# A change to a kernel

A Trainium2 kernel in raw Bass. Each change is traced through the code before it is run; then its result is given, and at the end why.

## The inputs

From the reference program:

~~~python
kernel_name = 'mk_flamingo_gated_d1_seqx_r4_d9bd2f'
~~~

The reference program's inputs, by name, type and shape:

~~~text
x: float32 [4, 1024, 256]
ctx_768: float32 [4, 154, 192]
g_xattn: float32 [1]
g_ffn: float32 [1]
L0_xattn_Wq: float32 [256, 1024]
L0_xattn_Wk: float32 [192, 1024]
L0_xattn_Wv: float32 [192, 1024]
L0_xattn_Wo: float32 [1024, 256]
L0_xattn_bo: float32 [256]
L0_ffn_up: float32 [8, 512, 256]
L0_ffn_gate: float32 [8, 512, 256]
L0_ffn_down: float32 [8, 256, 512]
L0_ffn_router: float32 [8, 256]
L0_ffn_w_up_s: float32 [512, 256]
L0_ffn_w_gate_s: float32 [512, 256]
L0_ffn_w_down_s: float32 [256, 512]
~~~

## The kernel

This version passes the check below. Parts that the changes do not touch are left out, as marked.

~~~python
from contextlib import ExitStack
import concourse.bass as bass
from concourse import mybir
P = 128
ALU = mybir.AluOpType
ACT = mybir.ActivationFunctionType
F32 = mybir.dt.float32
F32R = mybir.dt.float32r
I32 = mybir.dt.int32
BF16 = mybir.dt.bfloat16
AX_X = mybir.AxisListType.X
EPS = 1e-5
TILES = 4
BLK = TILES * P
def first(n):
    return isinstance(n, int) and n == 0
def attention(nc, x, ctxT, g_xattn, Wq, Wk, Wv, Wo, bo, x1_dram, xn2_dram):
    B, Nq, D = x.shape
# ... lines 19 to 23 left out
    NC = D // P
    KP = DC // 2
    PK = 2 * KEYS
    NB = B * Nq // BLK
# ... lines 28 to 31 left out
    with ExitStack() as ctx:
        def sb(name, shape, dt=F32):
            return ctx.enter_context(nc.sbuf_tensor(name, shape, dt))
        def sem(name):
            return ctx.enter_context(nc.semaphore(name))
# ... lines 37 to 51 left out
        xT = [sb(f"xT_{s}", [P, NC, BLK], F32R) for s in ("hi", "lo")]
# ... lines 53 to 55 left out
        tg = sb("tg", [P, 1])
# ... lines 57 to 62 left out
        ps = ctx.enter_context(nc.psum_tensor("ps", [P, 8, 512], F32))
# ... lines 64 to 73 left out
        w_in = [sem(f"w{i}_in") for i in range(5)]
        ident0 = sem("ident0"); ident_done = sem("ident_done"); zeroed = sem("zeroed")
        w_hi = sem("w_hi"); w_lo = sem("w_lo")
        gate_in = sem("gate_in"); tg_done = sem("tg_done"); tbo_done = sem("tbo_done")
        cx_in = sem("cx_in"); cx_hi = sem("cx_hi"); cx_lo = sem("cx_lo")
        kv_done = sem("kv_done"); kv_hi = sem("kv_hi"); kv_lo = sem("kv_lo")
        x_in = sem("x_in"); ln1 = sem("ln1"); xn_done = sem("xn_done"); xb_done = sem("xb_done")
        xt_done = sem("xt_done"); xt_hi = sem("xt_hi"); xt_lo = sem("xt_lo")
        q_done = sem("q_done"); q_hi = sem("q_hi"); q_lo = sem("q_lo")
        s_done = sem("s_done"); max_done = sem("max_done"); exp_done = sem("exp_done")
        rden_done = sem("rden_done"); p_done = sem("p_done")
        t_done = sem("t_done"); pt_hi = sem("pt_hi"); pt_lo = sem("pt_lo")
        pv_done = sem("pv_done"); o_hi = sem("o_hi"); o_lo = sem("o_lo")
        wo_done = sem("wo_done"); x1_done = sem("x1_done"); ln2 = sem("ln2"); xn2_done = sem("xn2_done")
        x1_out = sem("x1_out"); xn2_out = sem("xn2_out")
        chain = sem("chain"); pool_go = sem("pool_go"); dve_go = sem("dve_go")
        xb = x.rearrange("b (k t p) c -> (b k) p t c", t=TILES, p=P)
        x1b = x1_dram.rearrange("(n t p) c -> n p t c", t=TILES, p=P)
        xn2b = xn2_dram.rearrange("(n t p) c -> n p t c", t=TILES, p=P)
# ... lines 93 to 95 left out
        def _(sp):
            def load_ctx(b):
                sp.wait_ge(cx_lo, b + 1)
                sp.dma_start(cx_raw[:, :, 0:KEYS], cxb[b]).then_inc(cx_in, 16)
                sp.dma_start(cx_raw[:, :, KEYS:KEYS + MID], cxb[b, :, :, KA:KEYS]).then_inc(cx_in, 16)
                sp.dma_start(cx_raw[:, :, KEYS + MID:KEYS + P], cxb[b, :, :, 0:MID]).then_inc(cx_in, 16)
            def load_weight(i):
                w, _, p, m, stage = WEIGHTS[i]
                sp.dma_start(stage[0:p].rearrange("p (k n) -> p k n", k=m),
                             w.rearrange("(k p) n -> p k n", p=p)).then_inc(w_in[i], 16)
            sp.sem_inc(cx_lo, 1)
            load_weight(0)
            load_ctx(0)
            sp.dma_start(xw[:, 0], xb[0]).then_inc(x_in, 16)
            sp.dma_start(gate[:, :], g_xattn.rearrange("(a b) -> a b", a=1).broadcast_to([P, 1])).then_inc(gate_in, 16)
            sp.dma_start(tbo[:, :], bo.rearrange("(a b) -> a b", a=1).broadcast_to([P, D])).then_inc(gate_in, 16)
            load_weight(1)
            for i, before in ((2, 1), (3, 2), (4, 4)):
                sp.wait_ge(w_lo, before)
                load_weight(i)
            sp.wait_ge(w_lo, 5)
            def block_io(n, k, more):
                if more:
                    sp.wait_ge(x1_out, 16 * n + 1)
                    sp.dma_start(xw[:, 1 - k], xb[n + 1]).then_inc(x_in, 16)
                sp.wait_ge(x1_done, 4 * n + 8)
                sp.dma_start(x1b[n], xw[:, k]).then_inc(x1_out, 16)
                sp.wait_ge(xn2_done, n + 2)
                sp.dma_start(xn2b[n], xn).then_inc(xn2_out, 16)
            sp.sem_inc(x1_out, 1)
# ... lines 126 to 131 left out
            sp.wait_ge(x1_out, 16 * NB + 1)
            sp.wait_ge(xn2_out, 16 * NB + 1)
        @block.gpsimd
        def _(pool):
            pool.sem_inc(xn2_out, 1)
            pool.sem_inc(xn_done, 1)
            pool.sem_inc(xn2_done, 1)
            pool.memset(ident[:, :], 0.0).then_inc(ident0, 1)
            pool.wait_ge(ident0, 1)
            pool.affine_select(out=ident[:, :], in_=ident[:, :], compare_op=ALU.not_equal, fill=1.0,
                               base=0, pattern=[[-1, P]], channel_multiplier=1).then_inc(ident_done, 1)
# ... lines 143 to 145 left out
            def apply_ln1(n, k):
                pool.wait_ge(ln1, n + 1)
                pool.wait_ge(xn2_out, 16 * (n - 1) + 1 if not first(n) else 1)
                pool.sem_inc(pool_go, 1)
                for t in range(TILES):
                    pool.tensor_scalar(xn[:, t, :], xw[:, k, t, :], sc[0][:, 3, t:t + 1], sc[0][:, 4, t:t + 1],
                                       ALU.mult, ALU.add).then_inc(xn_done, 1)
            def add_bias(n, k):
                pool.wait_ge(xn_done, 4 * n + 5)
                pool.tensor_tensor(xw[:, k], xw[:, k], tbo[:, :].unsqueeze(1).broadcast_to([P, TILES, D]),
                                   ALU.add).then_inc(xb_done, 1)
            def apply_ln2(n, k, last):
# ... lines 158 to 160 left out
                pool.sem_inc(pool_go, 1)
# ... lines 162 to 165 left out
            def normalise(n, p):
                pool.wait_ge(rden_done, 8 * n + p + 1)
                pool.tensor_tensor(prob[:, p % 3].rearrange("p t (h k) -> p (t h) k", h=2),
                                   prob[:, p % 3].rearrange("p t (h k) -> p (t h) k", h=2),
                                   rden[:, p % 3].rearrange("p t h -> p (t h)").unsqueeze(2)
                                   .broadcast_to([P, 2 * TILES, KEYS]), ALU.mult).then_inc(p_done, 1)
# ... lines 172 to 178 left out
            def blk(n, k, last):
                for p in range(3, PAIRS):
                    normalise(n, p)
                    if p == 5 and not last:
                        apply_ln1(n + 1, 1 - k)
                    if p == 6 and not last:
                        add_bias(n + 1, 1 - k)
                if not last:
                    for p in range(3):
                        normalise(n + 1, p)
                apply_ln2(n, k, last)
# ... lines 190 to 195 left out
        def _(act):
            act.sem_inc(exp_done, 4)
            def weight_high(i):
                _, w, p, m, stage = WEIGHTS[i]
                act.wait_ge(w_in[i], 16)
                act.copy(w[0][:, :, :].rearrange("p k n -> p (k n)"), stage[0:p]).then_inc(w_hi, 1)
            def xt_high(n, c):
                act.wait_ge(xt_done, 2 * n + c + 1)
                act.copy(xT[0][:, c, :], ps[:, BQ, :]).then_inc(xt_hi, 1)
            def q_high(n, p):
                act.wait_ge(q_done, 8 * n + p + 1)
                act.copy(qT[0][:, p % 4, :], ps[:, BQ, :]).then_inc(q_hi, 1)
# ... lines 208 to 216 left out
            def pt_high(n, p, c):
                act.wait_ge(t_done, 3 * (8 * n + p) + c + 5)
                act.copy(pT[0][0:CH[c][1], c, :], ps[0:CH[c][1], BT + (3 * p + c) % 2, :]).then_inc(pt_hi, 1)
            def o_high(n, p):
                act.wait_ge(pv_done, 8 * n + p + 1)
                act.copy(oT[0][:, p, :], ps[:, BV, :]).then_inc(o_hi, 1)
            def cx_high(b):
                act.wait_ge(kv_done, 8 * b + 1)
                act.wait_ge(cx_in, 48 * b + 48)
                act.copy(cx[0][:, :, :], cx_raw[:, :, :]).then_inc(cx_hi, 1)
# ... lines 227 to 233 left out
            def v_high(b, j):
                r, c = V_PARTS[j]
                act.wait_ge(kv_done, 8 * b + j + 6)
                act.copy(vst[0][r, :, c], ps[r, BT + j, :].rearrange("p (a d) -> p a d", d=DH)).then_inc(kv_hi, 1)
# ... lines 238 to 270 left out
            def blk(n, b, k, last):
                for p in range(2, PAIRS):
                    step(n, b, k, p, last)
                if last:
                    o_high(n, 7)
                    return
                exps(n + 1, 0, 3)
                o_high(n, 7)
                exps(n + 1, 1, 0)
                q_high(n + 1, 2)
                exps(n + 1, 1, 1)
                q_high(n + 1, 3)
                exps(n + 1, 1, 2)
                if k == 1:
                    for j in range(4):
                        v_high(b + 1, j)
                for p in range(2):
                    step(n + 1, b + k, 1 - k, p, False)
# ... lines 289 to 291 left out
            act.activation(tg[:, :], gate[:, :], ACT.Tanh).then_inc(tg_done, 1)
# ... lines 293 to 318 left out
        def _(dve):
            def low(out, src, hi, done):
                dve.tensor_tensor(out, src, hi.bitcast(F32), ALU.subtract).then_inc(done, 1)
            dve.sem_inc(x1_done, 4)
            dve.sem_inc(o_lo, 1)
            dve.sem_inc(pt_lo, 2)
            def weight_low(i):
                _, w, p, m, stage = WEIGHTS[i]
                dve.wait_ge(w_hi, i + 1)
                low(w[1][:, :, :].rearrange("p k n -> p (k n)"), stage[0:p],
                    w[0][:, :, :].rearrange("p k n -> p (k n)"), w_lo)
# ... lines 330 to 332 left out
            def scale_link(which, base, i, done):
                v, m, s = mv[which][:, :, 1], mv[which][:, :, 0], sc[which]
                dve.wait_ge(chain, base + i + 1)
                step_, kind = divmod(i - 3, 3)
                if i == 0:
                    dve.sem_inc(dve_go, 1)
# ... lines 339 to 409 left out
            def residual(n, k, t):
# ... lines 411 to 413 left out
                dve.scalar_tensor_tensor(xw[:, k, t, :], ps[:, BT + t, 0:D], tg[:, 0:1], xw[:, k, t, :],
                                         ALU.mult, ALU.add).then_inc(x1_done, 1)
# ... lines 416 to 469 left out
            def blk(n, b, k, last):
                for p in range(2, PAIRS):
                    step(n, b, k, p, last)
                if last:
                    o_low(n, 7)
                    for t in range(TILES):
                        residual(n, k, t)
                    dve.sem_inc(chain, STAT)
                    for t in range(TILES):
                        x1_stats(n, k, t)
                    for i in range(LINKS):
                        x1_link(n, i)
                    return
                maxima(n + 1, 1, 0)
                recip(n + 1, 0)
                o_low(n, 7)
                q_low(n + 1, 2)
                residual(n, k, 0)
                maxima(n + 1, 1, 1)
                q_low(n + 1, 3)
                residual(n, k, 1)
                maxima(n + 1, 1, 2)
                residual(n, k, 2)
                maxima(n + 1, 1, 3)
                residual(n, k, 3)
                if k == 1:
                    for j in range(4):
                        v_low(b + 1, j)
                for p in range(2):
                    step(n + 1, b + k, 1 - k, p, False)
# ... lines 500 to 505 left out
            dve.sem_inc(chain, STAT)
            dve.wait_ge(tg_done, 1)
            dve.tensor_scalar(tbo[:, :], tbo[:, :], tg[:, 0:1], None, ALU.mult).then_inc(tbo_done, 1)
# ... lines 509 to 535 left out
        def _(pe):
# ... lines 537 to 557 left out
            def project_q(n, b, k, p):
# ... lines 559 to 566 left out
                mm3(ps[:, BQ, :], [(cut(wq, ALLP, c, slice(p * P, (p + 1) * P)), cut(xT, ALLP, c, ALLP))
                                   for c in range(NC)], True, True).then_inc(q_done, 1)
# ... lines 569 to 668 left out
            def blk(n, b, k, last):
                nxt = (n + 1, b + k, 1 - k)
                for p in range(2, PAIRS):
                    step(n, b, k, p, last)
                values(n, b, k, 7, 1)
                if not last:
                    scores(*nxt, 1, 0)
                values(n, b, k, 7, 2)
                if not last:
                    project_q(*nxt, 2)
                out_proj(n, 0, last)
                for t in range(1, TILES):
                    if not last:
                        scores(*nxt, 1, t)
                    if t == 1 and not last:
                        project_q(*nxt, 3)
                    out_proj(n, t, last)
                if last:
                    return
                if k == 1:
                    for j in range(4):
                        project_v(b + 1, j, n)
                for p in range(2):
                    step(*nxt, p, False)
            pe.sem_inc(kv_done, 1)
            pe.sem_inc(t_done, 4)
# ... lines 695 to 713 left out
            with pe.Fori(0, B - 1) as b:
                blk(2 * b, b, 0, False)
                blk(2 * b + 1, b, 1, False)
            blk(NB - 2, B - 1, 0, False)
            blk(NB - 1, B - 1, 1, True)
def feed_forward(nc, comb, x1_dram, g_ffn, gateT, upT, downT, routerT, gate_sT, up_sT, down_sT, out):
    T, D2 = comb.shape
    D = D2 // 2
    E, _, H = gateT.shape
    NC, HC = D // P, H // P
    NT = T // P
    NB = T // BLK
    ST = NT + E - 1
    SC = ST + 3
    EW = 3 * H * NC
    OOB = float(2 * T)
    assert HC * D == NC * H and NC == 2 and NT * E <= 256 and SC % 2 == 0
    with ExitStack() as outer:
        W = outer.enter_context(nc.sbuf_tensor("W", [P, E * EW], F32))
        Wv = W[:, :].rearrange("p (e w) -> p e w", e=E)
        ident = outer.enter_context(nc.sbuf_tensor("ident2", [P, P], F32))
        tg = outer.enter_context(nc.sbuf_tensor("tg2", [P, 1], F32))
        slot_token = outer.enter_context(nc.sbuf_tensor("slot_token", [P, SC], I32))
        tile_expert = outer.enter_context(nc.sbuf_tensor("tile_expert", [P, SC], I32))
        shared_and_route(nc, comb, x1_dram, g_ffn, gateT, upT, downT, routerT, gate_sT, up_sT, down_sT,
                         Wv, ident, tg, slot_token, tile_expert, OOB)
        routed_experts(nc, comb, W, ident, tg, slot_token, tile_expert, out, E, EW, H, T, ST)
def shared_and_route(nc, comb, x1_dram, g_ffn, gateT, upT, downT, routerT, gate_sT, up_sT, down_sT,
                     Wv, ident, tg, slot_token, tile_expert, OOB):
    T, D = comb.shape[0], comb.shape[1] // 2
    E, _, H = gateT.shape
    NC, HC, NT, NB = D // P, H // P, T // P, T // BLK
    SC = slot_token.shape[1]
    with ExitStack() as ctx:
        def sb(name, shape, dt=F32):
            return ctx.enter_context(nc.sbuf_tensor(name, shape, dt))
        def sem(name):
            return ctx.enter_context(nc.semaphore(name))
        xT = sb("xT_all", [P, NC, T])
        wg = [sb(f"wg_{s}", [P, NC, H], F32R) for s in ("hi", "lo")]
        wu = [sb(f"wu_{s}", [P, NC, H], F32R) for s in ("hi", "lo")]
        wd = [sb(f"wd_{s}", [P, HC, D], F32R) for s in ("hi", "lo")]
        xs = [sb(f"xs_{s}", [P, 2, NC, BLK], F32R) for s in ("hi", "lo")]
# ... lines 757 to 765 stand in the diff
        stage = Wv[:, E - 1, :]
        rT = sb("rT", [P, NC, E])
        rTs = [sb(f"rT_{s}", [P, NC, E], F32R) for s in ("hi", "lo")]
        gate = sb("gate2", [P, 1])
        before = sb("before", [P, P], BF16)
        ones = sb("ones", [P, P], BF16)
        count = sb("count", [P, P])
        upto = sb("upto", [P, E, E])
        token1 = sb("token1", [P, 1])
        desc = sb("desc", [P, E])
        c128 = sb("c128", [P, NT])
# ... lines 777 to 785 stand in the diff
        first = sb("first", [P, E])
        slot = sb("slot", [P, NT])
        sloti = sb("sloti", [P, 3, NT], I32)
        slotf = sb("slotf", [P, 2, NT])
# ... lines 790 to 800 stand in the diff
        h_hi = sem("h_hi"); h_lo = sem("h_lo"); y_done = sem("y_done"); base_done = sem("base_done")
        x1_in = [sem(f"x1_in{k}") for k in range(2)]; base_out = [sem(f"base_out{k}") for k in range(2)]; go = sem("go2"); routed = sem("routed")
        xn2b = comb[:, 0:D].rearrange("(n t p) c -> n p t c", t=TILES, p=P)
# ... lines 804 to 815 stand in the diff
            with sp.Fori(0, NB // 2 - 1) as i:
                for k in range(2):
                    sp.wait_ge(xt_ps, 4 * i + 2 * k + 2)
                    sp.dma_start(xl[:, k], xn2b[2 * i + k + 2]).then_inc(xl_in[k], 16)
            def base_io(i, k, more):
                sp.wait_ge(base_done, 8 * i + 4 * k + 8)
                sp.dma_start(baseb[2 * i + k], base[:, k]).then_inc(base_out[k], 16)
# ... lines 823 to 831 stand in the diff
            for k in range(2):
                base_io(NB // 2 - 1, k, False)
            for k in range(2):
# ... lines 835 to 841 stand in the diff
            pool.memset(upto[:, :, :], 1.0).then_inc(go, 1)
            pool.memset(ones[:, :], 1.0).then_inc(consts, 1)
            pool.memset(onehot[:, :, :], 0.0).then_inc(consts, 1)
            pool.iota(count[:, :], pattern=[[1, P]], base=0, channel_multiplier=0,
                      allow_small_or_imprecise_dtypes=True).then_inc(consts, 1)
            pool.iota(token1[:, :], pattern=[[0, 1]], base=1, channel_multiplier=1,
                      allow_small_or_imprecise_dtypes=True).then_inc(consts, 1)
            pool.wait_ge(go, 3)
            pool.affine_select(out=ident[:, :], in_=ident[:, :], compare_op=ALU.not_equal, fill=1.0,
                               base=0, pattern=[[-1, P]], channel_multiplier=1).then_inc(consts, 1)
            pool.affine_select(out=before[:, :], in_=before[:, :], compare_op=ALU.is_gt, fill=0.0,
# ... lines 853 to 873 stand in the diff
                                   ALU.subtract).then_inc(h_lo, 1)
# ... lines 875 to 895 stand in the diff
                act.wait_ge(gu_done, 4 * n + j + 1)
                act.activation(sg[:, j % 2, :], ps[:, 2 * (j % 2), :], ACT.Silu).then_inc(silu_done, 1)
# ... lines 898 to 907 stand in the diff
            def blk(n, k, last):
                silu(n, 2)
                high(n, 2)
                if not last:
                    x_high(n + 1, 1 - k)
                silu(n, 3)
                high(n, 3)
                if not last:
# ... lines 916 to 922 stand in the diff
            blk(NB - 1, 1, True)
        @block.vector
        def _(dve):
            links = [0]
            def link(i):
                links[0] += 1
                i.then_inc(link_s, 1)
                dve.wait_ge(link_s, links[0])
            dve.sem_inc(base_done, 4)
            dve.wait_ge(rt_in, 16)
# ... lines 933 to 953 stand in the diff
            link(dve.tensor_scalar(c128[:, :], count[:, 0:NT], float(P), None, ALU.mult))
            dve.wait_ge(logits, 1)
            lg = ps[:, LOG, 0:NT * E].rearrange("p (i e) -> p i e", e=E)
            def bc(ap, axis, shape):
                return ap.unsqueeze(axis).broadcast_to(shape)
            link(dve.tensor_reduce(top[:, :], lg, AX_X, ALU.max))
            link(dve.tensor_tensor(pick[:, :, :], lg, bc(top[:, :], 2, [P, NT, E]), ALU.is_equal))
            link(dve.tensor_tensor(pick[:, :, :], pick[:, :, :], bc(desc[:, :], 1, [P, NT, E]), ALU.mult))
# ... lines 962 to 971 stand in the diff
            link(dve.tensor_reduce(end[:, :], prod[:, :, :], AX_X, ALU.add))
            link(dve.tensor_tensor(first[:, :], end[:, :], tiles_of[:, :], ALU.subtract))
            link(dve.tensor_tensor(cmp[:, :, :], bc(count[:, 0:SC], 2, [P, SC, E]), bc(end[:, :], 1, [P, SC, E]),
# ... lines 975 to 980 stand in the diff
            link(dve.tensor_reduce(slot[:, :], pick[:, :, :], AX_X, ALU.add))
            link(dve.tensor_copy(sloti[:, 0, :], slot[:, :]))
# ... lines 983 to 1017 stand in the diff
                if not last:
                    x_low(n + 1, 1 - k)
                gated(n, 3)
                if not last:
                    gated(n + 1, 0)
# ... lines 1023 to 1029 stand in the diff
            blk(NB // 2 - 1, 1, True)
        @block.tensor
        def _(pe):
            def mm3(out, parts, first, last):
                n = 3 * len(parts)
                i = 0
                for a, b in parts:
                    for u, v in ((a[0], b[0]), (a[0], b[1]), (a[1], b[0])):
                        r = pe.matmul(out, u, v, start=first and i == 0, stop=last and i == n - 1)
                        i += 1
                return r
            def transposes(i, k):
                pe.wait_ge(xl_in[k], 16 * i + 16)
                for c in range(NC):
                    for t in range(TILES):
                        r = pe.transpose(ps[:, 2 * k + c, t * P:(t + 1) * P], xl[:, k, t, c * P:(c + 1) * P],
                                         ident[:, :])
# ... lines 1047 to 1052 stand in the diff
                             for c in range(NC)], True, True)
                return r
            def gate_up(n, k, j):
                if j == 0:
                    pe.wait_ge(xs_lo, 2 * NB + n + 1)
                for m, w in enumerate((wg, wu)):
                    r = mm3(ps[:, 2 * (j % 2) + m, :],
                            [([v[:, c, j * P:(j + 1) * P] for v in w], [v[:, k, c, :] for v in xs])
                             for c in range(NC)], True, True)
                r.then_inc(gu_done, 1)
            def down(n, j):
                pe.wait_ge(h_lo, 4 * n + j + 3)
                for t in range(TILES):
                    if j == 0:
                        pe.wait_ge(base_done, 4 * n + t + 1)
                    r = mm3(ps[:, 4 + t, 0:D], [([v[:, j, t * P:(t + 1) * P] for v in hT], [v[:, j, :] for v in wd])],
                            j == 0, j == HC - 1)
                    if j == HC - 1:
                        r.then_inc(y_done, 1)
            pe.wait_ge(consts, 7)
            pe.wait_ge(rt_lo, 1)
            transposes(0, 0)
            with pe.Fori(0, NB // 2 - 1) as i:
                transposes(i, 1)
                block_logits(i, 0)
                transposes(i + 1, 0)
                block_logits(i, 1)
# ... lines 1080 to 1086 stand in the diff
                      start=True, stop=False)
            for i in range(NT):
                r = pe.matmul(ps[:, RANK, (i + 1) * E:(NT + 1) * E].rearrange("p (i e) -> p i e", e=E), ones[:, :],
                              onehot[:, i, :].unsqueeze(1).broadcast_to([P, NT - i, E]),
# ... lines 1091 to 1103 stand in the diff
                gate_up(n, k, 3)
                down(n, 2)
                if not last:
                    pe.wait_ge(h_done, 4 * n + 3)
                    gate_up(n + 1, 1 - k, 0)
                down(n, 3)
# ... lines 1110 to 1116 stand in the diff
            blk(NB - 1, 1, True)
def routed_experts(nc, comb, W, ident, tg, slot_token, tile_expert, out, E, EW, H, T, ST):
    D = comb.shape[1] // 2
    NC, HC = D // P, H // P
    RING = LOOP = 4
    assert (ST - 3) % LOOP == 0
    with ExitStack() as ctx:
        def sb(name, shape, dt=F32):
            return ctx.enter_context(nc.sbuf_tensor(name, shape, dt))
        def sem(name):
            return ctx.enter_context(nc.semaphore(name))
        rows = [sb(f"rows{i}", [P, 2 * D]) for i in range(RING)]
        gidx = [sb(f"gidx{i}", [P, 1], I32) for i in range(2)]
        sidx = [sb(f"sidx{i}", [P, 1], I32) for i in range(2)]
        xT = sb("xT3", [P, 2, NC * P])
        sg = sb("sg3", [P, 2, H])
        h = sb("h3", [P, 2, H])
        hT = sb("hT3", [P, 2, HC * P])
        og = [sb(f"og{i}", [P, D]) for i in range(2)]
        ps = ctx.enter_context(nc.psum_tensor("ps3", [P, 8, 512], F32))
        XB, HB, YB = 4, 5, 6
        cleared = sem("cleared")
        g_idx = sem("g_idx"); s_idx = sem("s_idx"); issue = sem("issue")
        rows_in = [sem(f"rows_in{i}") for i in range(RING)]
        out_sent = [sem(f"out_sent{i}") for i in range(2)]
        xt_ps = sem("xt3_ps"); xt_sb = sem("xt3_sb"); gate_done = sem("gate3"); up_done = sem("up3"); silu_done = sem("silu3")
        h_done = sem("h3_done"); ht_ps = sem("ht3_ps"); ht_sb = sem("ht3_sb"); y_done = sem("y3")
        og_done = sem("og3")
        block = ctx.enter_context(nc.Block())
        def steps(eng, step):
            step(0, 1)
            step(0, 2)
            with eng.Fori(0, (ST - 3) // LOOP) as j:
# ... lines 1150 to 1152 left out
        def _(pool):
            last_token = pool.to_reg(T - 1)
            def gather(j, r):
# ... lines 1156 to 1159 left out
                if r >= 2:
                    pool.wait_ge(rows_in[(r - 2) % RING], 16 * (j * (LOOP // RING) + (r - 2) // RING + 1))
                    pool.sem_inc(issue, 1)
                pool.tensor_copy(gidx[r % 2][:, :], slot_token[:, bass.ds(col, 1)]).then_inc(g_idx, 1)
                pool.wait_ge(g_idx, i + 1)
                pool.sem_inc(issue, 1)
                pool.indirect_dma_start(rows[r % RING][:, :], None, comb,
                                        bass.IndirectOffsetOnAxis(gidx[r % 2][:, 0:1], 0),
                                        bounds_check=last_token, oob_is_err=False).then_inc(rows_in[r % RING], 16)
            def scatter(j, r):
                i = j * LOOP + r
                col = i if isinstance(i, int) else pool.snap(i)
                if r >= 2:
                    pool.wait_ge(out_sent[r % 2], 16 * (j * (LOOP // 2) + r // 2))
                    pool.sem_inc(issue, 1)
                pool.tensor_copy(sidx[r % 2][:, :], slot_token[:, bass.ds(col, 1)]).then_inc(s_idx, 1)
                pool.wait_ge(s_idx, i + 1)
                pool.wait_ge(og_done, i + 1)
                pool.sem_inc(issue, 1)
                pool.indirect_dma_start(out, bass.IndirectOffsetOnAxis(sidx[r % 2][:, 0:1], 0), og[r % 2][:, :],
# ... lines 1180 to 1194 left out
        def _(act):
            def rows_out(j, r):
                act.wait_ge(xt_ps, j * LOOP + r + 1)
                act.copy(xT[:, r % 2, :], ps[:, XB, 0:NC * P]).then_inc(xt_sb, 1)
            def silu(j, r):
                i = j * LOOP + r
                act.wait_ge(gate_done, i + 1)
                if r >= 2:
                    act.wait_ge(h_done, i - 1)
                act.activation(sg[:, r % 2, :], ps[:, 2 * (r % 2), :], ACT.Silu).then_inc(silu_done, 1)
# ... lines 1205 to 1211 left out
        def _(dve):
            def step(j, r):
                i = j * LOOP + r - 1
                r = r - 1
                dve.wait_ge(silu_done, i + 1)
                dve.wait_ge(up_done, i + 1)
                dve.tensor_tensor(h[:, r % 2, :], ps[:, 2 * (r % 2) + 1, :], sg[:, r % 2, :], ALU.mult)\
                   .then_inc(h_done, 1)
# ... lines 1220 to 1223 left out
                dve.wait_ge(y_done, i + 1)
                dve.scalar_tensor_tensor(og[r % 2][:, :], ps[:, YB + r % 2, 0:D], tg[:, 0:1],
                                         rows[r % RING][:, D:2 * D], ALU.mult, ALU.add).then_inc(og_done, 1)
# ... lines 1227 to 1229 left out
        def _(pe):
            def transposes(j, r):
# ... lines 1232 to 1235 left out
                for c in range(NC):
                    k = pe.transpose(ps[:, XB, c * P:(c + 1) * P], rows[r % RING][:, c * P:(c + 1) * P], ident[:, :])
                k.then_inc(xt_ps, 1)
            def expert_at(i):
                e = pe.value_load(tile_expert[0:1, bass.ds(i, 1)], min_val=0, max_val=E - 1)
                return pe.snap(e * EW)
            def product(j, r, m, at, done):
                for c in range(NC):
                    k = pe.matmul(ps[:, 2 * (r % 2) + m, :], xT[:, r % 2, c * P:(c + 1) * P],
                                  W[:, bass.ds(at + (2 * c + m) * H, H)], start=c == 0, stop=c == NC - 1)
                k.then_inc(done, 1)
            def h_transposes(j, r):
                i = j * LOOP + r
                pe.wait_ge(h_done, i + 1)
# ... lines 1250 to 1254 left out
            def down(j, r):
# ... lines 1256 to 1263 left out
                k.then_inc(y_done, 1)
            def step(j, r):
# ... lines 1266 to 1268 left out
                if r >= 2:
                    pe.wait_ge(h_done, i - 1)
# ... lines 1271 to 1282 left out
def program(nc, ins, out, tokens, dim):
    comb = nc.dram_tensor("comb_dram", (tokens, 2 * dim), F32).ap()
# ... lines 1285 to 1314 left out
~~~

## The check

Each version is built for the chip and then run in the instruction-level simulator with its race detector on. The run must end, and the outputs must be finite and agree with the reference within bounds. A version can fail by a data race, a semaphore race, a deadlock, NaN or inf, wrong values, a read of memory that it has not written, or a refusal by the build. The simulator fills memory that was never written with NaN and refuses most reads of bytes that still belong to an earlier tile.

## Change 1, to the kernel above

~~~diff
--- before.py
+++ after.py
@@ -757,9 +757,11 @@
         hT = [sb(f"hT_{s}", [P, HC, BLK], F32R) for s in ("hi", "lo")]
         work = sb("work", [P, 4096])
         xl = work[:, 0:2048].rearrange("p (a t c) -> p a t c", a=2, t=TILES)
-        row1 = work[:, 0:2048].bitcast(BF16).rearrange("p (i r) -> p i r", i=NT)
-        col1 = work[:, 2048:2048 + NT * SC // 2].bitcast(BF16).rearrange("p (i a) -> p i a", i=NT)
-        colv = work[:, 2048 + NT * SC // 2:2048 + 3 * NT * SC // 2].bitcast(BF16).rearrange("p (i w) -> p i w", i=NT)
+        hot = Wv[:, E - 2:E, :].rearrange("p e w -> p (e w)")
+        HOT = [0, NT * P // 2, (NT * P + NT * SC) // 2, (NT * P + 3 * NT * SC) // 2]
+        row1 = hot[:, HOT[0]:HOT[1]].bitcast(BF16).rearrange("p (i r) -> p i r", i=NT)
+        col1 = hot[:, HOT[1]:HOT[2]].bitcast(BF16).rearrange("p (i a) -> p i a", i=NT)
+        colv = hot[:, HOT[2]:HOT[3]].bitcast(BF16).rearrange("p (i w) -> p i w", i=NT)
         base = work[:, 0:2048].rearrange("p (a t c) -> p a t c", a=2, t=TILES)
         sg = work[:, 2048:3072].rearrange("p (a c) -> p a c", a=2)
         hf = work[:, 3072:4096].rearrange("p (a c) -> p a c", a=2)
@@ -777,9 +779,9 @@
         top = sb("top", [P, NT])
         pick = sb("pick", [P, NT, E])
         onehot = sb("onehot", [P, NT + 1, E], BF16)
-        many = sb("many", [P, E])
-        cmp = work[:, 0:SC * E].rearrange("p (a e) -> p a e", e=E)
-        cmpn = work[:, 512:512 + E * NT].rearrange("p (e i) -> p e i", e=E)
+        cmp = hot[:, HOT[3]:HOT[3] + SC * E].rearrange("p (a e) -> p a e", e=E)
+        cmpn = hot[:, HOT[3] + SC * E:HOT[3] + (SC + NT) * E].rearrange("p (e i) -> p e i", e=E)
+        ranks = sb("ranks", [P, (NT + 1) * E])
         tiles_of = sb("tiles_of", [P, E])
         prod = sb("prod", [P, E, E])
         end = sb("end", [P, E])
@@ -790,11 +792,12 @@
         tab = sb("tab", [P, 4, SC])
         et = sb("et", [P, SC])
         ps = ctx.enter_context(nc.psum_tensor("ps2", [P, 8, 512], F32))
-        LOG, RANK, TAB = 6, 7, 5
+        LOG, RANK, TAB = 6, 7, 0
         sh_in = sem("sh_in"); rt_in = sem("rt_in"); rt_lo = sem("rt_lo"); g_in = sem("g_in"); consts = sem("consts")
-        sh_hi = sem("sh_hi"); sh_lo = sem("sh_lo"); w_in = sem("w_in")
-        xl_in = [sem(f"xl_in{k}") for k in range(2)]; xt_ps = sem("xt_ps"); x_sum = sem("x_sum")
+        sh_hi = sem("sh_hi"); sh_lo = sem("sh_lo"); w_in = sem("w_in"); w_in_last = sem("w_in_last")
+        xl_in = [sem(f"xl_in{k}") for k in range(2)]; xt_ps = sem("xt_ps"); x_kept = [sem(f"x_kept{c}") for c in range(NC)]
         logits = sem("logits"); onehot_done = sem("onehot_done"); rank_done = sem("rank_done")
+        rank_read = sem("rank_read"); table_read = sem("table_read")
         place_done = sem("place_done"); table_done = sem("table_done"); tg_done = sem("tg2_done")
         link_s = sem("link2"); xs_hi = sem("xs_hi"); xs_lo = sem("xs_lo")
         gu_done = sem("gu_done"); silu_done = sem("silu_done"); h_done = sem("h_done")
@@ -804,12 +807,18 @@
         baseb = comb[:, D:2 * D].rearrange("(n t p) c -> n p t c", t=TILES, p=P)
         x1b = x1_dram.rearrange("(n t p) c -> n p t c", t=TILES, p=P)
         block = ctx.enter_context(nc.Block())
+        def load_expert(eng, e, w_in):
+            for j, w in enumerate((gateT, upT)):
+                eng.dma_start(Wv[:, e, 0:2 * NC * H].rearrange("p (k j h) -> p k j h", k=NC, j=2)[:, :, j, :],
+                              w[e].rearrange("(k p) h -> p k h", p=P)).then_inc(w_in, 16)
+            eng.dma_start(Wv[:, e, 2 * NC * H:3 * NC * H].rearrange("p (k c) -> p k c", k=HC),
+                          downT[e].rearrange("(k p) c -> p k c", p=P)).then_inc(w_in, 16)
         @block.sync
         def _(sp):
+            sp.dma_start(xl[:, 0], xn2b[0]).then_inc(xl_in[0], 16)
             sp.dma_start(rT[:, :, :], routerT.rearrange("(k p) e -> p k e", p=P)).then_inc(rt_in, 16)
+            sp.dma_start(xl[:, 1], xn2b[1]).then_inc(xl_in[1], 16)
             sp.dma_start(gate[:, :], g_ffn.rearrange("(a b) -> a b", a=1).broadcast_to([P, 1])).then_inc(g_in, 16)
-            sp.dma_start(xl[:, 0], xn2b[0]).then_inc(xl_in[0], 16)
-            sp.dma_start(xl[:, 1], xn2b[1]).then_inc(xl_in[1], 16)
             for j, w in enumerate((gate_sT, up_sT, down_sT)):
                 sp.dma_start(stage[:, j * 1024:(j + 1) * 1024].rearrange("p (k n) -> p k n", n=w.shape[1]),
                              w.rearrange("(k p) n -> p k n", p=P)).then_inc(sh_in, 16)
@@ -823,9 +832,12 @@
                 if more:
                     sp.wait_ge(base_out[k], 16 * i + 16)
                     sp.dma_start(base[:, k], x1b[2 * i + k + 2]).then_inc(x1_in[k], 16)
-            sp.wait_ge(table_done, 1)
+            sp.wait_ge(xt_ps, 2 * NB)
             for k in range(2):
                 sp.dma_start(base[:, k], x1b[k]).then_inc(x1_in[k], 16)
+            sp.wait_ge(table_done, 1)
+            for e in (E - 2, E - 1):
+                load_expert(sp, e, w_in_last)
             with sp.Fori(0, NB // 2 - 1) as i:
                 base_io(i, 0, True)
                 base_io(i, 1, True)
@@ -835,7 +847,6 @@
                 sp.wait_ge(base_out[k], 16 * (NB // 2))
         @block.gpsimd
         def _(pool):
-            pool.sem_inc(x_sum, 2)
             pool.sem_inc(h_lo, 2)
             pool.memset(ident[:, :], 0.0).then_inc(go, 1)
             pool.memset(before[:, :], 1.0).then_inc(go, 1)
@@ -853,21 +864,8 @@
                                base=0, pattern=[[1, P]], channel_multiplier=-1).then_inc(consts, 1)
             pool.affine_select(out=upto[:, :, :], in_=upto[:, :, :], compare_op=ALU.is_ge, fill=0.0,
                                base=0, pattern=[[1, E], [-1, E]], channel_multiplier=0).then_inc(consts, 1)
-            def load_expert(e):
-                for j, w in enumerate((gateT, upT)):
-                    pool.dma_start(Wv[:, e, 0:2 * NC * H].rearrange("p (k j h) -> p k j h", k=NC, j=2)[:, :, j, :],
-                                   w[e].rearrange("(k p) h -> p k h", p=P)).then_inc(w_in, 16)
-                pool.dma_start(Wv[:, e, 2 * NC * H:3 * NC * H].rearrange("p (k c) -> p k c", k=HC),
-                               downT[e].rearrange("(k p) c -> p k c", p=P)).then_inc(w_in, 16)
-            for e in range(E - 1):
-                load_expert(e)
-            with pool.Fori(0, NB // 2) as i:
-                for k in range(2):
-                    pool.wait_ge(xs_lo, 4 * i + 2 * k + 2)
-                    pool.tensor_tensor(xT[:, :, bass.ds(i * (2 * BLK) + k * BLK, BLK)], xs[0][:, k].bitcast(F32),
-                                       xs[1][:, k].bitcast(F32), ALU.add).then_inc(x_sum, 1)
-            pool.wait_ge(sh_lo, 3)
-            load_expert(E - 1)
+            for e in range(E - 2):
+                load_expert(pool, e, w_in)
             def h_low(n, j):
                 pool.wait_ge(h_hi, 4 * n + j + 1)
                 pool.tensor_tensor(hT[1][:, j, :], hf[:, j % 2, :], hT[0][:, j, :].bitcast(F32),
@@ -875,21 +873,30 @@
             with pool.Fori(0, NB) as n:
                 for j in range(HC):
                     h_low(n, j)
-            pool.wait_ge(w_in, 16 * 3 * E)
+            pool.wait_ge(w_in, 16 * 3 * (E - 2))
+            pool.wait_ge(w_in_last, 16 * 3 * 2)
         @block.scalar
         def _(act):
             act.wait_ge(g_in, 16)
             act.activation(tg[:, :], gate[:, :], ACT.Tanh).then_inc(tg_done, 1)
-            with act.Fori(0, NB // 2) as i:
-                for k in range(2):
-                    act.wait_ge(x_sum, 2 * i + k + 1)
-                    for c in range(NC):
-                        act.wait_ge(xt_ps, 4 * i + 2 * k + c + 1)
-                        act.copy(xs[0][:, k, c, :], ps[:, 2 * k + c, :]).then_inc(xs_hi, 1)
-            for j, w in enumerate((wg, wu, wd)):
+            def rows_high(i, k):
+                for c in range(NC):
+                    act.wait_ge(xt_ps, 4 * i + 2 * k + c + 1)
+                    if c == 0:
+                        act.copy(xT[:, 0, bass.ds(i * (2 * BLK) + k * BLK, BLK)], ps[:, 2 * k, :])\
+                           .then_inc(x_kept[0], 1)
+                    act.copy(xs[0][:, k, c, :], ps[:, 2 * k + c, :]).then_inc(xs_hi, 1)
+            def weight_high(j):
+                w = (wg, wu, wd)[j]
                 act.wait_ge(sh_in, 48)
                 act.copy(w[0][:, :, :].rearrange("p k n -> p (k n)"), stage[:, j * 1024:(j + 1) * 1024])\
                    .then_inc(sh_hi, 1)
+            with act.Fori(0, NB // 2 - 1) as i:
+                for k in range(2):
+                    rows_high(i, k)
+            for k in range(2):
+                rows_high(NB // 2 - 1, k)
+                weight_high(k)
             def x_high(n, k):
                 act.copy(xs[0][:, k], xT[:, :, bass.ds(n * BLK, BLK)]).then_inc(xs_hi, 1)
             def silu(n, j):
@@ -898,10 +905,11 @@
             def high(n, j):
                 act.wait_ge(h_done, 4 * n + j + 1)
                 act.copy(hT[0][:, j, :], hf[:, j % 2, :]).then_inc(h_hi, 1)
-            act.wait_ge(x_sum, NB + 2)
+            for c in range(NC):
+                act.wait_ge(x_kept[c], NB)
             act.wait_ge(logits, 1)
             x_high(0, 0)
-            act.wait_ge(table_done, 1)
+            weight_high(2)
             for j in range(2):
                 silu(0, j)
                 high(0, j)
@@ -916,7 +924,9 @@
                     for j in range(2):
                         silu(n + 1, j)
                         high(n + 1, j)
-            with act.Fori(0, NB // 2 - 1) as i:
+            blk(0, 0, False)
+            blk(1, 1, False)
+            with act.Fori(1, NB // 2 - 1) as i:
                 blk(2 * i, 0, False)
                 blk(2 * i + 1, 1, False)
             blk(NB - 2, 0, False)
@@ -933,21 +943,41 @@
             link(dve.tensor_copy(rTs[0][:, :, :], rT[:, :, :]))
             dve.tensor_tensor(rTs[1][:, :, :], rT[:, :, :], rTs[0][:, :, :].bitcast(F32), ALU.subtract)\
                .then_inc(rt_lo, 1)
-            with dve.Fori(0, NB // 2) as i:
-                for k in range(2):
-                    for c in range(NC):
-                        dve.wait_ge(xs_hi, 4 * i + 2 * k + c + 1)
-                        dve.tensor_tensor(xs[1][:, k, c, :], ps[:, 2 * k + c, :], xs[0][:, k, c, :].bitcast(F32),
-                                          ALU.subtract).then_inc(xs_lo, 1)
-            for j, w in enumerate((wg, wu, wd)):
+            def rows_low(i, k):
+                for c in range(NC):
+                    dve.wait_ge(xs_hi, 4 * i + 2 * k + c + 1)
+                    dve.tensor_tensor(xs[1][:, k, c, :], ps[:, 2 * k + c, :], xs[0][:, k, c, :].bitcast(F32),
+                                      ALU.subtract).then_inc(xs_lo, 1)
+                dve.tensor_copy(xT[:, 1, bass.ds(i * (2 * BLK) + k * BLK, BLK)], ps[:, 2 * k + 1, :])\
+                   .then_inc(x_kept[1], 1)
+            def weight_low(j):
+                w = (wg, wu, wd)[j]
                 dve.wait_ge(sh_hi, j + 1)
                 dve.tensor_tensor(w[1][:, :, :].rearrange("p k n -> p (k n)"), stage[:, j * 1024:(j + 1) * 1024],
                                   w[0][:, :, :].rearrange("p k n -> p (k n)").bitcast(F32),
                                   ALU.subtract).then_inc(sh_lo, 1)
+            with dve.Fori(0, NB // 2 - 1) as i:
+                for k in range(2):
+                    rows_low(i, k)
+            for k in range(2):
+                rows_low(NB // 2 - 1, k)
+                weight_low(k)
             def x_low(n, k):
                 dve.wait_ge(xs_hi, n + 2 * NB + 1)
                 dve.tensor_tensor(xs[1][:, k], xT[:, :, bass.ds(n * BLK, BLK)], xs[0][:, k].bitcast(F32),
                                   ALU.subtract).then_inc(xs_lo, 1)
+            def gated(n, j):
+                dve.wait_ge(h_lo, 4 * n + j + 1)
+                dve.wait_ge(silu_done, 4 * n + j + 1)
+                dve.tensor_tensor(hf[:, j % 2, :], ps[:, 2 * (j % 2) + 1, :], sg[:, j % 2, :],
+                                  ALU.mult).then_inc(h_done, 1)
+            def add_base(n, i, k):
+                dve.wait_ge(x1_in[k], 16 * i + 16)
+                for t in range(TILES):
+                    dve.wait_ge(y_done, 4 * n + t + 1)
+                    dve.scalar_tensor_tensor(base[:, k, t, :], ps[:, 4 + t, 0:D], tg[:, 0:1], base[:, k, t, :],
+                                             ALU.mult, ALU.add).then_inc(base_done, 1)
+            dve.wait_ge(x_kept[1], NB)
             x_low(0, 0)
             dve.wait_ge(consts, 7)
             link(dve.tensor_scalar(desc[:, :], count[:, 0:E], -1.0, float(E), ALU.mult, ALU.add))
@@ -962,10 +992,16 @@
             link(dve.tensor_reduce(top[:, :], pick[:, :, :], AX_X, ALU.max))
             dve.tensor_tensor(onehot[:, 0:NT, :], pick[:, :, :], bc(top[:, :], 2, [P, NT, E]), ALU.is_equal)\
                .then_inc(onehot_done, 1)
+            weight_low(2)
+            dve.wait_ge(tg_done, 1)
+            gated(0, 0)
             dve.wait_ge(rank_done, 1)
-            rank = ps[:, RANK, 0:NT * E].rearrange("p (i e) -> p i e", e=E)
-            link(dve.tensor_copy(many[:, :], ps[:, RANK, NT * E:NT * E + E]))
-            link(dve.tensor_tensor(cmpn[:, :, :], bc(c128[:, :], 1, [P, E, NT]), bc(many[:, :], 2, [P, E, NT]),
+            dve.tensor_copy(ranks[:, :], ps[:, RANK, 0:(NT + 1) * E]).then_inc(rank_read, 1)
+            gated(0, 1)
+            dve.wait_ge(rank_read, 1)
+            rank = ranks[:, 0:NT * E].rearrange("p (i e) -> p i e", e=E)
+            many = ranks[:, NT * E:(NT + 1) * E]
+            link(dve.tensor_tensor(cmpn[:, :, :], bc(c128[:, :], 1, [P, E, NT]), bc(many, 2, [P, E, NT]),
                                    ALU.is_lt))
             link(dve.tensor_reduce(tiles_of[:, :], cmpn[:, :, :], AX_X, ALU.add))
             link(dve.tensor_tensor(prod[:, :, :], upto[:, :, :], bc(tiles_of[:, :], 1, [P, E, E]), ALU.mult))
@@ -975,6 +1011,8 @@
                                    ALU.is_ge))
             link(dve.tensor_reduce(et[:, :], cmp[:, :, :], AX_X, ALU.add))
             dve.tensor_scalar(tile_expert[:, :], et[:, :], float(E - 1), None, ALU.min).then_inc(routed, 1)
+            gated(0, 2)
+            x_low(1, 1)
             link(dve.scalar_tensor_tensor(pick[:, :, :], bc(first[:, :], 1, [P, NT, E]), float(P), rank,
                                           ALU.mult, ALU.add))
             link(dve.tensor_tensor(pick[:, :, :], pick[:, :, :], onehot[:, 0:NT, :], ALU.mult))
@@ -983,35 +1021,26 @@
             link(dve.tensor_scalar(sloti[:, 1, :], sloti[:, 0, :], P - 1, None, ALU.bitwise_and))
             link(dve.tensor_scalar(sloti[:, 2, :], sloti[:, 0, :], 7, None, ALU.logical_shift_right))
             link(dve.tensor_copy(slotf[:, :, :], sloti[:, 1:3, :]))
+            gated(0, 3)
             dve.tensor_tensor(row1, bc(count[:, :], 1, [P, NT, P]), bc(slotf[:, 0, :], 2, [P, NT, P]),
                               ALU.is_equal).then_inc(place_done, 1)
+            gated(1, 0)
             link(dve.tensor_tensor(col1, bc(count[:, 0:SC], 1, [P, NT, SC]), bc(slotf[:, 1, :], 2, [P, NT, SC]),
                                    ALU.is_equal))
             dve.tensor_scalar(colv[:, :, 0:SC], col1, token1[:, 0:1], None, ALU.mult).then_inc(place_done, 1)
             dve.tensor_tensor(colv[:, :, SC:2 * SC], col1, bc(count[:, 0:NT], 2, [P, NT, SC]), ALU.mult)\
                .then_inc(place_done, 1)
+            add_base(0, 0, 0)
+            gated(1, 1)
             dve.wait_ge(table_done, 1)
             link(dve.tensor_copy(tab[:, 0, :], ps[:, TAB, 0:SC]))
-            link(dve.scalar_tensor_tensor(tab[:, 1, :], ps[:, TAB, SC:2 * SC], float(P), tab[:, 0, :],
-                                          ALU.mult, ALU.add))
+            dve.scalar_tensor_tensor(tab[:, 1, :], ps[:, TAB, SC:2 * SC], float(P), tab[:, 0, :],
+                                     ALU.mult, ALU.add).then_inc(table_read, 1)
+            dve.wait_ge(table_read, 1)
             link(dve.tensor_scalar(tab[:, 2, :], tab[:, 0, :], 0.0, OOB, ALU.is_equal, ALU.mult))
             dve.scalar_tensor_tensor(slot_token[:, :], tab[:, 1, :], -1.0, tab[:, 2, :], ALU.add, ALU.add)\
                .then_inc(routed, 1)
             dve.wait_ge(routed, 2)
-            def gated(n, j):
-                dve.wait_ge(h_lo, 4 * n + j + 1)
-                dve.wait_ge(silu_done, 4 * n + j + 1)
-                dve.tensor_tensor(hf[:, j % 2, :], ps[:, 2 * (j % 2) + 1, :], sg[:, j % 2, :],
-                                  ALU.mult).then_inc(h_done, 1)
-            def add_base(n, i, k):
-                dve.wait_ge(x1_in[k], 16 * i + 16)
-                for t in range(TILES):
-                    dve.wait_ge(y_done, 4 * n + t + 1)
-                    dve.scalar_tensor_tensor(base[:, k, t, :], ps[:, 4 + t, 0:D], tg[:, 0:1], base[:, k, t, :],
-                                             ALU.mult, ALU.add).then_inc(base_done, 1)
-            dve.wait_ge(tg_done, 1)
-            for j in range(2):
-                gated(0, j)
             def blk(i, k, last):
                 n = 2 * i + k
                 gated(n, 2)
@@ -1023,7 +1052,8 @@
                 add_base(n, i, k)
                 if not last:
                     gated(n + 1, 1)
-            with dve.Fori(0, NB // 2 - 1) as i:
+            blk(0, 1, False)
+            with dve.Fori(1, NB // 2 - 1) as i:
                 blk(i, 0, False)
                 blk(i, 1, False)
             blk(NB // 2 - 1, 0, False)
@@ -1047,6 +1077,7 @@
                     r.then_inc(xt_ps, 1)
             def block_logits(i, k):
                 pe.wait_ge(xs_lo, 4 * i + 2 * k + 2)
+                pe.wait_ge(x_kept[1], 2 * i + k + 1)
                 for t in range(TILES):
                     r = mm3(ps[:, LOG, bass.ds(i * (2 * TILES * E) + (k * TILES + t) * E, E)],
                             [([w[:, k, c, t * P:(t + 1) * P] for w in xs], [w[:, c, :] for w in rTs])
@@ -1080,7 +1111,7 @@
             transposes(NB // 2 - 1, 1)
             block_logits(NB // 2 - 1, 0)
             block_logits(NB // 2 - 1, 1).then_inc(logits, 1)
-            pe.wait_ge(sh_lo, 3)
+            pe.wait_ge(sh_lo, 2)
             gate_up(0, 0, 0)
             pe.wait_ge(onehot_done, 1)
             pe.matmul(ps[:, RANK, 0:(NT + 1) * E], before[:, :], onehot[:, :, :].rearrange("p i e -> p (i e)"),
@@ -1091,13 +1122,20 @@
                               start=False, stop=i == NT - 1)
             r.then_inc(rank_done, 1)
             gate_up(0, 0, 1)
-            pe.wait_ge(place_done, 3)
-            for i in range(NT):
-                r = pe.matmul(ps[:, TAB, 0:2 * SC], row1[:, i, :], colv[:, i, :], start=i == 0, stop=i == NT - 1)
-            r.then_inc(table_done, 1)
-            def blk(n, k, last):
+            pe.wait_ge(sh_lo, 3)
+            pe.wait_ge(rank_read, 1)
+            def slot_table():
+                pe.wait_ge(place_done, 3)
+                for i in range(NT):
+                    r = pe.matmul(ps[:, TAB, 0:2 * SC], row1[:, i, :], colv[:, i, :], start=i == 0,
+                                  stop=i == NT - 1)
+                r.then_inc(table_done, 1)
+                pe.wait_ge(table_read, 1)
+            def blk(n, k, last, table=False):
                 down(n, 0)
                 pe.wait_ge(h_done, 4 * n + 1)
+                if table:
+                    slot_table()
                 gate_up(n, k, 2)
                 down(n, 1)
                 pe.wait_ge(h_done, 4 * n + 2)
@@ -1110,7 +1148,9 @@
                 if not last:
                     pe.wait_ge(h_done, 4 * n + 4)
                     gate_up(n + 1, 1 - k, 1)
-            with pe.Fori(0, NB // 2 - 1) as i:
+            blk(0, 0, False)
+            blk(1, 1, False, table=True)
+            with pe.Fori(1, NB // 2 - 1) as i:
                 blk(2 * i, 0, False)
                 blk(2 * i + 1, 1, False)
             blk(NB - 2, 0, False)
~~~

### Trace

1. Hunks in order.
 - row1, col1, colv, cmp and cmpn move from `work` to `hot`, the two last expert slots of W. `many` becomes a slice of the new `ranks`.
 - TAB goes from bank 5 to bank 0. `x_sum` goes; `x_kept[c]`, `rank_read`, `table_read` and `w_in_last` arrive.
 - sp: reordered first loads, base loads after `xt_ps >= 2*NB`, experts E-2 and E-1 after `table_done`.
 - Pool: no xT sums, loads experts 0..E-3.
 - ACT and DVE: direct copies into xT, weights split around the last rows, block 0 and block 1 peeled.
 - DVE: gated, x_low and add_base woven into routing.
 - PE: one more wait in block_logits, and the slot table moved inside blk(1).

2. Shapes. The old `work[:, 0:2048]` as BF16 split into (NT, 128) gives NT = 32, so T = 4096 and NB = 8. The stage slices give H = 512, D = 256, EW = 3072. The asserts leave E = 8 or 4; with E = 8, SC = 42. HOT = [0, 2048, 2720, 4064], cmp ends at 4400, cmpn at 4656, inside 6144. `hot` has unit stride, so merging and bitcast are legal.

3. Does `hot` hit the staged shared weights? Stage is hot columns 3072..6143. colv covers stage 0..991, cmp 992..1327, cmpn 1328..1583: parts of stages 0 and 1. Their readers are weight_high(0),(1), covered by `sh_hi`, and weight_low(0),(1), earlier on DVE with linked waits following. Stage 2 starts at 2048, untouched, and weight_low(2) also precedes cmpn. No clash.

4. Do the late expert DMAs overwrite live data? sp waits `table_done`. PE's table matmuls waited `place_done` 3, which follows every DVE use of cmp, cmpn and col1; row1 and colv are read by those same matmuls. Stage 2 is covered by `sh_lo` 3. No pool load touches E-2 now. Pool finally waits 288 (E = 8) and 96, full totals of separate semaphores, so no partial count is accepted.

5. xs without `x_sum`. rows_high(1,0) overwrites xs[0][:,0] after `xt_ps >= 5`. PE issues transposes(1,0) after block_logits(0,0), and the Trainium skill's TensorE page states that matmuls start and complete in program order, so those reads are done. block_logits(0,0) had waited `xs_lo` 2, covering DVE's reads. For k = 1, transposes(1,1) follow block_logits(0,1). At i = 3 the same order holds after the loop.

6. PSUM banks 0..3. ACT reads bank 2k twice for c = 0 (xT, xs) before `xs_hi`, and DVE starts on it only after. DVE reads bank 2k+1 again for xT; would the next transpose overwrite it? `pe.wait_ge(x_kept[1], 2 * i + k + 1)` stands before the transposes that reuse the bank: (0,0) needs 1, (0,1) needs 2, last needs 8. Each semaphore has one incrementing engine.

7. xT readers. ACT waits both `x_kept` at 8, then `logits`, then x_high(0,0). DVE waits x_kept[1] 8 and `xs_hi` 17, which follows ACT's own copies. Both halves are written for all eight blocks; half 0 by ACT, half 1 by DVE.

8. `work`. base overlaps xl: sp waits `xt_ps` 16, two increments for each of 8 blocks, so every xl read has ended. sg and hf no longer share with col1 or colv, which makes early silu legal. The first base loads are issued before the `table_done` wait, so add_base(0,0,0) can proceed.

9. LOG bank 6 and RANK bank 7 against down(0,0), which writes banks 4..7. PE waits `rank_read` 1 first; that copy follows the linked LOG reads on DVE. Later routing uses `ranks` in SBUF, and DVE waits `rank_read` before cmpn. 264 columns fit in ranks and in the bank. gate_up(0,0) needs only wg and wu (`sh_lo` 2), and down gets wd through `sh_lo` 3.

10. Deadlock in the weave, by hand.
 - gated(0,0): h_lo 1 (initial 2), silu_done 1 from gate_up(0,0). Then rank_done, ranks copy, gated(0,1) after gate_up(0,1).
 - PE: down(0,0) needs h_lo 3 from high(0,0); h_done 1; gate_up(0,2). DVE gated(0,2) follows; ACT high(0,2), x_high(1,1) gives xs_hi 18; x_low(1,1) gives xs_lo 18.
 - gate_up(0,3) needs h_done 2; gated(0,3) follows. gate_up(1,0) needs h_done 3 and xs_lo 18; gated(1,0) needs silu_done 5 and h_lo 5.
 - down(0,3) needs h_lo 6, after gated(0,3), giving y_done 4 for add_base; base_done reaches 8. gate_up(1,1) needs h_done 4; gated(1,1) passes.
 - PE down(1,0) needs h_lo 7 and base_done 5..8, h_done 5, then place_done 3, which DVE reached before add_base. Table, table_done, DVE read, table_read. No wait depends on its own successor.

11. TAB in bank 0. Before it, h_done 5 means gated(1,0) ran, after silu(1,0), so banks 0 and 1 are free. DVE reads bank 0 while PE waits `table_read`; gate_up(1,1,2) comes after. ACT may be on bank 2 and DVE on bank 3. Each table read has one PSUM operand.

12. Peeled loops. DVE did exactly blk(0,0)'s sequence: gated(0,2), x_low(1,1), gated(0,3), gated(1,0), add_base, gated(1,1). Then blk(0,1), i = 1..2, and the last pair at i = 3. ACT and PE peel n = 0 and 1, loop 2..5, finish 6 and 7. xs[.][:,1] for block 1 is free since ACT waited `logits`. Counts match.

13. Space for E = 8, per partition: W 98304, xT 32768, wg and wu 16384, wd 8192, xs 16384, hT 16384, work 16384, ident2 512: 205312. The small ones: constants (rT, rTs, gate2, before, ones, count, upto, token1, desc, c128) 1640; top, pick, onehot 1680; tiles_of, prod, end, first 352; slot, sloti, slotf 768; tab, et 840; slot_token, tile_expert 336; tg2 4; ranks 1056: 6676. Total 211988, against 208 KiB = 212992 by the Trainium skill's SBUF page. About 1000 bytes remain, and rounding to 32 bytes would cost some 200. It fits, narrowly.

14. No fault was reached. The riskiest new access is the second DVE read of the transpose bank for xT, closed by `pe.wait_ge(x_kept[1], 2 * i + k + 1)`; next comes the table in bank 0, closed by h_done 5 and `table_read`. What is left is the thin SBUF margin and race-detector strictness over same-engine order. The forecast is that the version passes.

Verdict before the run: it passes the check (chance of passing: 87 in 100).

### Result

The version passed the check.

## Why change 1 passed

A near version failed with a semaphore race:

~~~text
SemaphoreRace: PE (I-8958) waits for semaphore $160 x_kept >= 2, which can be met by Activation (I-6261) (incremented it to 2) and also by DVE (I-6464) (incremented it to 3): on hardware the wait may pass after either.
~~~

From that version to this one (the hunks that bear on the fault; 4 others are left out):

~~~diff
--- before.py
+++ after.py
@@ -795,6 +795,6 @@
         LOG, RANK, TAB = 6, 7, 0
         sh_in = sem("sh_in"); rt_in = sem("rt_in"); rt_lo = sem("rt_lo"); g_in = sem("g_in"); consts = sem("consts")
-        sh_hi = sem("sh_hi"); sh_lo = sem("sh_lo"); w_in = sem("w_in")
-        xl_in = [sem(f"xl_in{k}") for k in range(2)]; xt_ps = sem("xt_ps"); x_kept = sem("x_kept")
+        sh_hi = sem("sh_hi"); sh_lo = sem("sh_lo"); w_in = sem("w_in"); w_in_last = sem("w_in_last")
+        xl_in = [sem(f"xl_in{k}") for k in range(2)]; xt_ps = sem("xt_ps"); x_kept = [sem(f"x_kept{c}") for c in range(NC)]
         logits = sem("logits"); onehot_done = sem("onehot_done"); rank_done = sem("rank_done")
         rank_read = sem("rank_read"); table_read = sem("table_read")
@@ -883,5 +884,6 @@
                     act.wait_ge(xt_ps, 4 * i + 2 * k + c + 1)
                     if c == 0:
-                        act.copy(xT[:, 0, bass.ds(i * (2 * BLK) + k * BLK, BLK)], ps[:, 2 * k, :]).then_inc(x_kept, 1)
+                        act.copy(xT[:, 0, bass.ds(i * (2 * BLK) + k * BLK, BLK)], ps[:, 2 * k, :])\
+                           .then_inc(x_kept[0], 1)
                     act.copy(xs[0][:, k, c, :], ps[:, 2 * k + c, :]).then_inc(xs_hi, 1)
             def weight_high(j):
@@ -904,5 +906,6 @@
                 act.wait_ge(h_done, 4 * n + j + 1)
                 act.copy(hT[0][:, j, :], hf[:, j % 2, :]).then_inc(h_hi, 1)
-            act.wait_ge(x_kept, 2 * NB)
+            for c in range(NC):
+                act.wait_ge(x_kept[c], NB)
             act.wait_ge(logits, 1)
             x_high(0, 0)
@@ -947,5 +950,5 @@
                                       ALU.subtract).then_inc(xs_lo, 1)
                 dve.tensor_copy(xT[:, 1, bass.ds(i * (2 * BLK) + k * BLK, BLK)], ps[:, 2 * k + 1, :])\
-                   .then_inc(x_kept, 1)
+                   .then_inc(x_kept[1], 1)
             def weight_low(j):
                 w = (wg, wu, wd)[j]
@@ -975,4 +978,5 @@
                     dve.scalar_tensor_tensor(base[:, k, t, :], ps[:, 4 + t, 0:D], tg[:, 0:1], base[:, k, t, :],
                                              ALU.mult, ALU.add).then_inc(base_done, 1)
+            dve.wait_ge(x_kept[1], NB)
             x_low(0, 0)
             dve.wait_ge(consts, 7)
@@ -1074,5 +1078,5 @@
             def block_logits(i, k):
                 pe.wait_ge(xs_lo, 4 * i + 2 * k + 2)
-                pe.wait_ge(x_kept, 4 * i + 2 * k + 2)
+                pe.wait_ge(x_kept[1], 2 * i + k + 1)
                 for t in range(TILES):
                     r = mm3(ps[:, LOG, bass.ds(i * (2 * TILES * E) + (k * TILES + t) * E, E)],
~~~

The easiest place to break is the new DVE copy `xT[:, 1, ...]` from `ps[:, 2 * k + 1, :]`. It runs after the subtract that raises `xs_lo`, so `xs_lo` alone does not tell PE that the bank is free for the next transpose. What closes this is `pe.wait_ge(x_kept[1], 2 * i + k + 1)` in `block_logits`. Only DVE increments that semaphore, once per block, and the transposes that reuse the banks come later on PE.

The near version had one `x_kept`, incremented by both ACT and DVE, and PE waited for `4 * i + 2 * k + 2`. For block 0 that is 2. ACT can supply both counts from blocks 0 and 1, because `transposes(0, 1)` precedes `block_logits(0, 0)`. This is the message: `x_kept >= 2` met by Activation (I-6261), or by DVE (I-6464), which brought it to 3. PE could then pass and let `transposes(1, 0)` write bank 1 while DVE still copies it. That overwrite is inferred and was not run.

The message shows the rule: an increment that a wait did not count, and by which the wait could also be met in place of a counted one, must be ordered after the wait or after the increments that the wait counted, and here the increments of ACT and DVE were ordered in neither way. Splitting into `x_kept[0]` and `x_kept[1]` satisfies it. ACT's final waits take both at NB = 8, and DVE waits for its own at 8 before `x_low(0, 0)`. The simulator pass does not settle chip behaviour.

The trace in hindsight. The forecast was right. Step 6 decided it: it asked whether the next transpose could overwrite the second DVE read and closed that with the `x_kept[1]` wait, noting one incrementing engine per semaphore. The needed values 1, 2 and 8 recount correctly. Step 4 noted that `w_in` and `w_in_last` are separate semaphores waited at their full totals, 288 and 96, though it did not name the incrementing engines.

The space total in step 13 recounts to 211988 bytes, a little below about 208 KiB. The result settles both doubts left in step 14 for this checker: the allocation fits, and the race detector accepts the ordering, with bank 0 used for the table. It says nothing about timing or about a chip.

To carry over. When a change adds a second reader of a PSUM bank after the increment that used to free it, check that the new release wait cannot be met without that reader's increment; a counter shared by two engines whose increments are not ordered can reach the value without it.
